# Bank reassignment and reordering of the W1 centring and W2 weight sums in the first MoE stage, with PE warm-up matmuls around attention

A Trainium2 kernel in raw Bass, reviewed for correctness before it was run.

## The reference

~~~python
import numpy as np
import jax
import jax.numpy as jnp
def _softmax(x, axis=-1):
    return jax.nn.softmax(x, axis=axis)
def _gelu(x):
    return jax.nn.gelu(x, approximate=True)
def _silu(x):
    return jax.nn.silu(x)
def _sigmoid(x):
    return jax.nn.sigmoid(x)
def _layernorm(x, axis=-1, eps=1e-05):
    m = jnp.mean(x, axis=axis, keepdims=True)
    v = jnp.var(x, axis=axis, keepdims=True)
    return (x - m) / jnp.sqrt(v + eps)
def _scatter_add(tgt, idx, src, axis=0):
    return tgt.at[idx].add(src)
def _segment_sum(src, seg, n):
    return jax.ops.segment_sum(src, seg, n)
kernel_name = 'mk_macaron_d1_jaxref_r8_c78214'
def setup_inputs(seed: int=0):
    np.random.seed(seed)
    _w = jnp.asarray
    def _L0_attn_setup():
        import jax, jax.numpy as jnp
        import numpy as np
        import math
        DIM = 128
        NUM_HEADS = 8
        HEAD_DIM = DIM // NUM_HEADS // 2
        DEPTH = 6
        LAMBDA_INIT = 0.8 - 0.6 * math.exp(-0.3 * DEPTH)
        EPS = 1e-05
        key = jax.random.key(seed)
        ks = jax.random.split(key, 10)
        B, S = (2, 256)
        x = jax.random.normal(ks[0], (B, S, DIM), dtype=jnp.float32)
        sc = DIM ** (-0.5)
        Wq = jax.random.normal(ks[1], (DIM, DIM), dtype=jnp.float32) * sc
        Wk = jax.random.normal(ks[2], (DIM, DIM), dtype=jnp.float32) * sc
        Wv = jax.random.normal(ks[3], (DIM, DIM), dtype=jnp.float32) * sc
        Wo = jax.random.normal(ks[4], (DIM, DIM), dtype=jnp.float32) * sc
        lq1 = jax.random.normal(ks[5], (HEAD_DIM,), dtype=jnp.float32) * 0.1
        lk1 = jax.random.normal(ks[6], (HEAD_DIM,), dtype=jnp.float32) * 0.1
        lq2 = jax.random.normal(ks[7], (HEAD_DIM,), dtype=jnp.float32) * 0.1
        lk2 = jax.random.normal(ks[8], (HEAD_DIM,), dtype=jnp.float32) * 0.1
        return {'x': x, 'Wq': Wq, 'Wk': Wk, 'Wv': Wv, 'Wo': Wo, 'lq1': lq1, 'lk1': lk1, 'lq2': lq2, 'lk2': lk2}
    _L0_attn_in = _L0_attn_setup()
    def _L0_ffn_setup():
        import jax, jax.numpy as jnp
        import numpy as np
        E = 8
        K = 2
        D = 128
        F = 512
        EPS = 1e-05
        def _layernorm(h, g, b):
            mu = h.mean(axis=-1, keepdims=True)
            var = ((h - mu) ** 2).mean(axis=-1, keepdims=True)
            return (h - mu) * jax.lax.rsqrt(var + EPS) * g[:, None, :] + b[:, None, :]
        key = jax.random.key(seed)
        ks = jax.random.split(key, 8)
        B, S = (2, 256)
        x = jax.random.normal(ks[0], (B, S, D), dtype=jnp.float32)
        Wr = jax.random.normal(ks[1], (D, E), dtype=jnp.float32) / np.sqrt(D)
        br = jnp.zeros((E,), dtype=jnp.float32)
        W1 = jax.random.normal(ks[2], (E, D, F), dtype=jnp.float32) / np.sqrt(D)
        b1 = jnp.zeros((E, F), dtype=jnp.float32)
        g1 = jnp.ones((E, F), dtype=jnp.float32)
        be1 = jnp.zeros((E, F), dtype=jnp.float32)
        W2 = jax.random.normal(ks[3], (E, F, D), dtype=jnp.float32) / np.sqrt(F)
        b2 = jnp.zeros((E, D), dtype=jnp.float32)
        g2 = jnp.ones((E, D), dtype=jnp.float32)
        be2 = jnp.zeros((E, D), dtype=jnp.float32)
        return {'x': x, 'Wr': Wr, 'br': br, 'W1': W1, 'b1': b1, 'g1': g1, 'be1': be1, 'W2': W2, 'b2': b2, 'g2': g2, 'be2': be2}
    _L0_ffn_in = _L0_ffn_setup()
    _d = {'L0_attn_x': _L0_attn_in['x'], 'L0_attn_Wq': _L0_attn_in['Wq'], 'L0_attn_Wk': _L0_attn_in['Wk'], 'L0_attn_Wv': _L0_attn_in['Wv'], 'L0_attn_Wo': _L0_attn_in['Wo'], 'L0_attn_lq1': _L0_attn_in['lq1'], 'L0_attn_lk1': _L0_attn_in['lk1'], 'L0_attn_lq2': _L0_attn_in['lq2'], 'L0_attn_lk2': _L0_attn_in['lk2'], 'L0_ffn_Wr': _L0_ffn_in['Wr'], 'L0_ffn_br': _L0_ffn_in['br'], 'L0_ffn_W1': _L0_ffn_in['W1'], 'L0_ffn_b1': _L0_ffn_in['b1'], 'L0_ffn_g1': _L0_ffn_in['g1'], 'L0_ffn_be1': _L0_ffn_in['be1'], 'L0_ffn_W2': _L0_ffn_in['W2'], 'L0_ffn_b2': _L0_ffn_in['b2'], 'L0_ffn_g2': _L0_ffn_in['g2'], 'L0_ffn_be2': _L0_ffn_in['be2']}
    _x0 = _d['L0_attn_x']
    _d['L0_attn_x'] = jax.random.normal(jax.random.fold_in(jax.random.key(seed), 1), (8, 256, 128), dtype=_x0.dtype)
    del _x0
    return _d
def reference(L0_attn_x, L0_attn_Wq, L0_attn_Wk, L0_attn_Wv, L0_attn_Wo, L0_attn_lq1, L0_attn_lk1, L0_attn_lq2, L0_attn_lk2, L0_ffn_Wr, L0_ffn_br, L0_ffn_W1, L0_ffn_b1, L0_ffn_g1, L0_ffn_be1, L0_ffn_W2, L0_ffn_b2, L0_ffn_g2, L0_ffn_be2):
    def _L0_attn_ref(x, Wq, Wk, Wv, Wo, lq1, lk1, lq2, lk2):
        import jax, jax.numpy as jnp
        import numpy as np
        import math
        DIM = 128
        NUM_HEADS = 8
        HEAD_DIM = DIM // NUM_HEADS // 2
        DEPTH = 6
        LAMBDA_INIT = 0.8 - 0.6 * math.exp(-0.3 * DEPTH)
        EPS = 1e-05
        B, S, D = x.shape
        H, hd = (NUM_HEADS, HEAD_DIM)
        scaling = hd ** (-0.5)
        q = (x @ Wq.T).reshape(B, S, 2 * H, hd).transpose(0, 2, 1, 3) * scaling
        k = (x @ Wk.T).reshape(B, S, 2 * H, hd).transpose(0, 2, 1, 3)
        v = (x @ Wv.T).reshape(B, S, H, 2 * hd).transpose(0, 2, 1, 3)
        scores = jnp.einsum('bhqd,bhkd->bhqk', q, k)
        scores = jnp.nan_to_num(scores)
        causal = jnp.triu(jnp.full((S, S), -jnp.inf, dtype=scores.dtype), 1)
        attn = jax.nn.softmax(scores + causal, axis=-1)
        lam1 = jnp.exp(jnp.sum(lq1 * lk1))
        lam2 = jnp.exp(jnp.sum(lq2 * lk2))
        lam = lam1 - lam2 + LAMBDA_INIT
        attn = attn.reshape(B, H, 2, S, S)
        w = attn[:, :, 0] - lam * attn[:, :, 1]
        o = jnp.einsum('bhqk,bhkd->bhqd', w, v)
        o = o * jax.lax.rsqrt(jnp.mean(o * o, axis=-1, keepdims=True) + EPS)
        o = o * (1.0 - LAMBDA_INIT)
        o = o.transpose(0, 2, 1, 3).reshape(B, S, H * 2 * hd)
        return o @ Wo.T
    def _L0_ffn_ref(x, Wr, br, W1, b1, g1, be1, W2, b2, g2, be2):
        import jax, jax.numpy as jnp
        import numpy as np
        E = 8
        K = 2
        D = 128
        F = 512
        EPS = 1e-05
        def _layernorm(h, g, b):
            mu = h.mean(axis=-1, keepdims=True)
            var = ((h - mu) ** 2).mean(axis=-1, keepdims=True)
            return (h - mu) * jax.lax.rsqrt(var + EPS) * g[:, None, :] + b[:, None, :]
        B, S, _ = x.shape
        xt = x.reshape(-1, D)
        logits = xt @ Wr + br
        p = jax.nn.softmax(logits, axis=-1)
        probs, idx = jax.lax.top_k(p, K)
        probs = probs / probs.sum(axis=-1, keepdims=True)
        h = jnp.einsum('td,edf->etf', xt, W1) + b1[:, None, :]
        h = _layernorm(jax.nn.relu(h), g1, be1)
        y = jnp.einsum('etf,efd->etd', h, W2) + b2[:, None, :]
        y = _layernorm(jax.nn.relu(y), g2, be2)
        gate = (jax.nn.one_hot(idx, E, dtype=x.dtype) * probs[..., None]).sum(axis=1)
        out = jnp.einsum('te,etd->td', gate, y)
        return out.reshape(B, S, D)
    x = L0_attn_x
    x = x + 0.5 * _L0_ffn_ref(_layernorm(x, axis=-1), L0_ffn_Wr, L0_ffn_br, L0_ffn_W1, L0_ffn_b1, L0_ffn_g1, L0_ffn_be1, L0_ffn_W2, L0_ffn_b2, L0_ffn_g2, L0_ffn_be2)
    x = x + _L0_attn_ref(_layernorm(x, axis=-1), L0_attn_Wq, L0_attn_Wk, L0_attn_Wv, L0_attn_Wo, L0_attn_lq1, L0_attn_lk1, L0_attn_lq2, L0_attn_lk2)
    x = x + 0.5 * _L0_ffn_ref(_layernorm(x, axis=-1), L0_ffn_Wr, L0_ffn_br, L0_ffn_W1, L0_ffn_b1, L0_ffn_g1, L0_ffn_be1, L0_ffn_W2, L0_ffn_b2, L0_ffn_g2, L0_ffn_be2)
    return x
_drawn_inputs = setup_inputs
def setup_inputs(seed=0):
    import zlib
    import numpy as np
    out = dict(_drawn_inputs(seed))
    spreads = {'L0_ffn_br': (0.0, 0.1),
     'L0_ffn_b1': (0.0, 0.1),
     'L0_ffn_g1': (1.0, 0.2),
     'L0_ffn_be1': (0.0, 0.1),
     'L0_ffn_b2': (0.0, 0.1),
     'L0_ffn_g2': (1.0, 0.2),
     'L0_ffn_be2': (0.0, 0.1)}
    factors = {'L0_attn_lq1': 3.871, 'L0_attn_lk1': 3.058}
    for name, (base, spread) in spreads.items():
        noise = np.random.default_rng([zlib.crc32(name.encode()), seed]).standard_normal(out[name].shape)
        drawn = base * np.exp(spread * noise) if base else spread * noise
        out[name] = jnp.asarray(drawn.astype(out[name].dtype))
    for name, factor in factors.items():
        out[name] = (out[name] * factor).astype(out[name].dtype)
    return out
~~~

## The kernel before

This version passed the check below.

Parts that the change does not touch are left out, as marked.

~~~python
from contextlib import ExitStack
import math
import concourse.bass as bass
from concourse import mybir
F32 = mybir.dt.float32
BF16 = mybir.dt.bfloat16
I32 = mybir.dt.int32
U32 = mybir.dt.uint32
ALU = mybir.AluOpType
ACT = mybir.ActivationFunctionType
X = mybir.AxisListType.X
P = 128
BATCH, SEQ, DIM = 8, 256, 128
TOK = BATCH * SEQ
TT = TOK // P
NE, TOPK, FF = 8, 2, 512
FC = FF // P
SLOT_TILES = TOPK * TOK // P + NE - 1
PAIRS = (SLOT_TILES + 1) // 2
EPS = 1e-5
BIG = 3.0e38
HEADS, HD, SUB = 8, 8, 16
VD = DIM // HEADS
SLOTS, MAXSLOT = 8, 6
LAMBDA_INIT = 0.8 - 0.6 * math.exp(-0.3 * 6)
GUARD = 2.0 ** 60
A_STEPS, B_STEPS, D_STEPS = 8, 3, 5
PACK = 8
YBASE = TOPK * TT
# ... lines 30 to 48 left out
def build(nc, x, Wq, Wk, Wv, Wo, lq1, lk1, lq2, lk2, Wr, br, W1, b1, g1, be1, W2, b2, g2, be2, out, stages=("f1", "at", "f2")):
    with ExitStack() as ctx:
        def sb(name, shape, dt=F32):
            return ctx.enter_context(nc.sbuf_tensor(name, shape, dt))
        def sem(name):
            return ctx.enter_context(nc.semaphore(name))
        banks = ctx.enter_context(nc.psum_tensor("bank", [P, 8, 512], F32))
        bank = [banks[:, i, :] for i in range(8)]
        quad = banks[:, 3:7, :]
        xn_dram = nc.dram_tensor("xn_scratch", [TOK, DIM], F32).ap()
        y_dram = nc.dram_tensor("y_scratch", [YBASE + TOPK * TOK + 40 * P, DIM], F32).ap()
        xs = sb("xs", [P, TT, DIM])
        xn = sb("xn", [P, TT, DIM])
        w1s = sb("w1s", [P, NE * FF])
        early = sb("early", [P, HEADS * 2 * 3 * P])
        w2s = early[:, 0:NE * FC * DIM].rearrange("p (a c d) -> p a c d", a=NE, c=FC)
        w2c = sb("w2c", [P, NE * FC * DIM])
        wrs = sb("wrs", [P, NE])
        rows = early[0:96, 5632:5632 + P]
        cols = sb("cols", [P, 96])
        wmix = early[:, 4096:4096 + NE * DIM]
        axn = sb("axn", [P, 2, DIM])
        sel17 = axn
        mask16 = sb("mask16", [16, NE])
        b2p = sb("b2p", [P, NE * DIM])
        g2b = sb("g2b", [P, NE * DIM])
        be2r = sb("be2r", [NE, DIM])
        be2p = sb("be2p", [P, DIM])
        rep8 = sb("rep8", [NE, P])
        own_t = sb("own_t", [P, TT])
        be2x = sb("be2x", [P, TT, DIM])
        gmix = sb("gmix", [P, TOPK, TT, NE])
        gsum = sb("gsum", [P, TT * NE])
        gsT = sb("gsT", [P, P])
        brb = sb("brb", [P, NE])
        b1lo = sb("b1lo", [32, P])
        b1hi = sb("b1hi", [32, 3, P], BF16)
        b1p = sb("b1p", [3, NE * FF], BF16)
        ident = sb("ident", [P, P])
        ones = sb("ones", [P, P])
        iota_rep = sb("iota_rep", [P, P, 8], BF16)
        tcol16 = sb("tcol16", [P, TOPK * TT], BF16)
        ones16 = sb("ones16", [P, P], BF16)
        before = sb("before", [P, P], BF16)
        eps_c = sb("eps_c", [P, 1])
        e_lt = sb("e_lt", [P, NE, NE])
        first_w = sb("first_w", [P, NE])
        lo_iota = sb("lo_iota", [P, P])
        tile_iota = sb("tile_iota", [P, 48])
        row_id = sb("row_id", [P, 1])
        spare = sb("spare", [P, 40])
        xnT = sb("xnT", [P, 2, 4, P])
        stats = sb("stats", [P, TT, 6])
        mv = sb("mv", [P, TT, 2])
        sdev = sb("sdev", [P, TT])
        rstd = sb("rstd", [P, TT])
# ... lines 105 to 221 left out
        A = {n: sem(f"at_{n}") for n in a_names}
# ... lines 223 to 227 left out
        N_IDENT, N_REP, N_EPS, N_MASK, N_CENTER, NCONST = 1, 2, 3, 5, 6, 18
        NMASK = 18
        LOADED = [(0, 0), (4 * 16, 4 * 16, 0, 0)]
# ... lines 231 to 286 left out
        def logit_bank(h, first):
            return bank[(2, 5)[h] if first else (5, 6)[h]]
        def own_rows(act, h):
            act.wait_ge(s_wmix, h + 1)
            for a in range(4):
                e = 4 * h + a
                last = act.activation(wmix[0:16, e * DIM:(e + 1) * DIM], bank[6 + h][0:16, a * DIM:(a + 1) * DIM], ACT.Copy,
                                      scale=mask16[:, e:e + 1])
            last.then_inc(s_mixed, 1)
        def own_bias(act, a, b):
            for t in range(a, b):
                last = act.activation(be2x[:, t, :], be2p[:], ACT.Copy, scale=own_t[:, t:t + 1])
            last.then_inc(s_be2x, 1)
        def moe_scalar(act, S, first):
# ... lines 301 to 305 left out
            if first:
                deviations(0, 4)
                for g in range(1, 4):
                    deviations(4 * g, 4 * g + 4)
                    turned_rows(act, S, g - 1, first)
                    if g == 1:
                        act.wait_ge(s_cols, 1)
                        act.copy(cols[:], bank[6][:, 0:96]).then_inc(s_colc, 1)
                        act.wait_ge(s_cols, 2)
                        act.copy(be2p[:], bank[7][:, 0:DIM]).then_inc(s_colc, 1)
            else:
                deviations(TT - 2, TT)
            turned_rows(act, S, 3, first)
            if first:
                hidden_weights_back(act, range(0, 3))
                act.wait_ge(s_ld_w2, 16)
                w2g = w2c[:].rearrange("p (a d) -> p a d", d=DIM)
                w2v = w2s[:].rearrange("p a c d -> p (a c) d")
                def scaled(h):
                    for a in range(16 * h, 16 * h + 16):
                        last = act.activation(w2g[:, a, :], w2v[:, a, :], ACT.Copy, scale=cols[:, a:a + 1])
                    last.then_inc(s_w2g, 1)
                scaled(0)
                hidden_weights_back(act, range(3, 6))
                scaled(1)
            act.wait_ge(S["top"], 1)
            act.activation(gden[:], mw[:], ACT.Exp).then_inc(S["gexp"], 1)
            if first:
                act.wait_ge(A["lam"], 1)
                act.activation(lam_e[:], lam_s[:], ACT.Exp).then_inc(A["lame"], 1)
                hidden_weights_back(act, range(6, 8))
                act.wait_ge(A["wT"], 1)
                for j, scale in ((0, HD ** -0.5), (3, 1.0 - LAMBDA_INIT)):
                    act.activation(wqkvo[:, j], bank[2][:, j * P:(j + 1) * P], ACT.Copy, scale=scale)
                act.copy(wqkvo[:, 1:3], bank[2][:, P:3 * P].rearrange("p (a b) -> p a b", a=2)).then_inc(A["wTc"], 1)
                act.wait_ge(s_const, NCONST)
                own_rows(act, 0)
            act.wait_ge(S["gTp"], 1)
            act.copy(gsT[:], bank[5][:, 0:P]).then_inc(S["gTc"], 1)
            def copy_xT(m, u, k=2):
                act.wait_ge(S["xTp"], m + 1)
                if not (isinstance(m, int) and m < 2):
                    act.wait_ge(S["h"], m - 1)
                act.activation(xT[:, u, 0:k, :], bank[0][:, 0:k * P].rearrange("p (j e) -> p j e", j=k), ACT.Copy, bias=1.0).then_inc(S["xTc"], 1)
            def relu(m, u, k=2):
                act.wait_ge(S["h"], m + 1)
                if not (isinstance(m, int) and m < 2):
                    act.wait_ge(S["hTp"], m - 1)
                    act.wait_ge(S["bn"], m - 1)
                act.activation(hh[:, u, 0:k, :], banks[:, 1 + 2 * u:1 + 2 * u + k, :], ACT.Relu).then_inc(S["relu"], 1)
            def sqrt1(m, u, k=2):
                act.wait_ge(S["mv1"], m + 1)
                act.activation(sd1[:, u, 0:k], mv1[:, u, 0:k, 1], ACT.Sqrt, bias=eps_c[:]).then_inc(S["sq1"], 1)
            def sqrt2(m, u, k=2):
                act.wait_ge(S["mv2"], m + 1)
                act.activation(sd2[:, u, 0:k], mv2[:, u, 0:k, 1], ACT.Sqrt, bias=eps_c[:]).then_inc(S["sq2"], 1)
            def finish(m, u, k=2):
                act.wait_ge(S["yz"], m + 1)
                if not (isinstance(m, int) and m < 2):
                    act.wait_ge(S[f"yst{u}"], (m - u) * 16)
                for j in range(k):
                    last = act.activation(yo[:, u, j, :], yz[:, u, j, :], ACT.Copy, scale=r2[:, u, j:j + 1])
                last.then_inc(S["yf"], 1)
            def body(n, u, kx=2, kh=2, k=2, lag=True):
                act.wait_ge(S["hTp"], n + 1)
                if not (isinstance(n, int) and n < 2):
                    act.wait_ge(S["A"], n - 1)
                act.copy(hT[:, u, 0:k, :], banks[:, 5:5 + k, :]).then_inc(S["hTc"], 1)
# ... lines 374 to 418 left out
        def logits(pe, S, g, first):
            pe.wait_ge(S["xnTc"], g + 1)
            for j in range(4):
                t = 4 * g + j
                last = pe.matmul(logit_bank(g // 2, first)[:, t * NE:(t + 1) * NE], turned_slot(g)[:, j, :], wrs[:], start=True, stop=True)
            last.then_inc(S["lgp"], 1)
        def moe_tensor(pe, S, first):
            def keep_warm(n, bk):
                for _ in range(n):
                    pe.matmul(bank[bk][:], ones16[:], iota_rep[:, 0:64, :].rearrange("p a b -> p (a b)"), start=True, stop=True)
            if first:
                turn_rows(pe, S, 0, first)
                pe.wait_ge(s_ld_w, 16 * 7)
                pe.wait_ge(s_const, N_REP)
                pe.transpose(bank[6][:, 0:96], rows, ident[0:96, 0:96]).then_inc(s_cols, 1)
                pe.matmul(bank[7][:, 0:DIM], rep8[:], be2r[:], start=True, stop=True).then_inc(s_cols, 1)
                for g in range(1, 4):
                    turn_rows(pe, S, g, first)
# ... lines 437 to 440 left out
            if first:
                hidden_weights(pe, range(0, 3))
            else:
                keep_warm(10, 7)
            pe.wait_ge(s_const, NCONST)
            pe.wait_ge(S["picked"], 1)
            pe.matmul(bank[3][:, 0:NE], before[:], picked[:, 0, :], start=True, stop=True)
            pe.matmul(bank[3][:, NE:TT * NE], before[:], picked[:, 1:TT, :], start=True, stop=False)
            for t in range(TT - 2, -1, -1):
                w = TT - 1 - t
                pe.matmul(bank[3][:, (t + 1) * NE:TT * NE].rearrange("p (a b) -> p a b", b=NE), ones16[:],
                          picked[:, t:t + 1, :].to_broadcast([P, w, NE]), start=False, stop=(t == 0),
                          skip_group_check=(t > 0))
            for t in range(TT):
                last = pe.matmul(bank[4][:, 0:NE], ones16[:], picked[:, t, :], start=(t == 0), stop=(t == TT - 1))
            last.then_inc(S["rankp"], 1)
            if first:
                hidden_weights(pe, range(3, 6))
            else:
                keep_warm(26, 5)
            for c in range(TOPK * TT):
                if c % 16 == 0:
                    pe.wait_ge(S["oh"], c // 16 + 1)
                last = pe.matmul(bank[5][:, 0:80], oh_lo[:, :, c], oh_hi[:, :, :, c].rearrange("p s e -> p (s e)"), start=(c == 0),
                                 stop=(c == TOPK * TT - 1))
            last.then_inc(S["slotp"], 1)
            if first:
                hidden_weights(pe, range(6, 8))
                pe.wait_ge(s_ld_a, 80)
                for j in range(4):
                    last = pe.transpose(bank[2][:, j * P:(j + 1) * P], wrow[:, j, :], ident[:])
                last.then_inc(A["wT"], 1)
                weight_sums(pe, 0, range(FC))
                weight_sums(pe, 1, range(FC))
                pe.wait_ge(s_mixed, 1)
                pe.matmul(bank[3][:], sel17[:, 0, :], wmix[:, 0:512], start=True, stop=True).then_inc(s_wmix, 1)
            else:
                keep_warm(14, 6)
            pe.wait_ge(S["gsum"], 1)
            pe.transpose(bank[5][:, 0:P], gsum[:], ident[:]).then_inc(S["gTp"], 1)
            pe.wait_ge(S["eid"], 1)
            def turn_x(m, i, u, k=2):
                if not (isinstance(m, int) and m == 0):
                    pe.wait_ge(S["xTc"], m)
                for j in range(k):
                    pe.wait_ge(S[f"xg{2 * u + j}"], i * 16 + 16)
                    last = pe.transpose(bank[0][:, j * P:j * P + P], xg[:, 2 * u + j, :], ident[:])
                last.then_inc(S["xTp"], 1)
            def hidden(m, u, es):
                pe.wait_ge(S["xTc"], m + 1)
                if not (isinstance(m, int) and m < 2):
                    pe.wait_ge(S["relu"], m - 1)
                for j, e in enumerate(es):
                    last = pe.matmul(bank[1 + 2 * u + j][:], xT[:, u, j, :], w1s[:, bass.ds(e * FF, FF)], start=True, stop=True)
                last.then_inc(S["h"], 1)
            def turn_h(n, u, k=2):
                pe.wait_ge(S["relu"], n + 1)
                if not (isinstance(n, int) and n == 0):
                    pe.wait_ge(S["hTc"], n)
                for j in range(k):
                    for c in range(FC):
                        last = pe.transpose(bank[5 + j][:, c * P:c * P + P], hh[:, u, j, c * P:(c + 1) * P], ident[:])
                last.then_inc(S["hTp"], 1)
            def second(n, u, es):
                pe.wait_ge(S["hTc"], n + 1)
                if not (isinstance(n, int) and n < 1):
                    pe.wait_ge(S["ya"], n)
                for j, e in enumerate(es):
                    for c in range(FC):
                        last = pe.matmul(bank[7][:, j * DIM:(j + 1) * DIM], hT[:, u, j, c * P:(c + 1) * P],
                                         w2c[:, bass.ds(e * (FC * DIM) + c * DIM, DIM)], start=(c == 0), stop=(c == FC - 1))
                last.then_inc(S["A"], 1)
            def body(n, i, u, e, kx=2, kh=2, k=2):
# ... lines 514 to 519 left out
            def shared_bias(q):
                pe.matmul(bank[BE2_BANKS[q]][:], gsT[:], be2x[:, 4 * q:4 * q + 4, :], start=True, stop=True).then_inc(S["be2"], 1)
            if first:
                pe.wait_ge(s_colc, 2 + NE - 1)
                turn_x(0, 0, 0)
                pe.wait_ge(s_mixed, 2)
                pe.matmul(bank[4][:], sel17[:, 0, :], wmix[:, 512:1024], start=True, stop=True).then_inc(s_wmix, 1)
                for h in range(2):
                    pe.matmul(bank[6 + h][:], sel17[:, 1, :], wmix[:, 512 * h:512 * h + 512], start=True, stop=True).then_inc(s_b2m, 1)
                pe.wait_ge(s_colc, 2 + NE)
                pe.wait_ge(A["wTc"], 1)
            else:
# ... lines 532 to 567 left out
        def row_stats(dve, S, a, b):
            for t in range(a, b):
                dve.bn_stats(stats[:, t, :], xs[:, t, :]).then_inc(S["lstep"], 1)
            for t in range(a, b):
                dve.wait_ge(S["lstep"], t + 1)
                dve.bn_aggr(mv[:, t, :], stats[:, t, :]).then_inc(S["mv"], 1)
        def row_norm(dve, S, step, a, b, n, root=True):
            dve.wait_ge(S["sd"], n)
            if root:
# ... lines 577 to 580 left out
        def moe_vector(dve, S, step, first):
            if first:
                dve.wait_ge(s_ld_x, 16)
            if first:
# ... lines 585 to 589 left out
                dve.wait_ge(s_brb, 16)
                dve.wait_ge(s_const, NCONST)
            else:
                row_stats(dve, S, TT - 2, TT)
# ... lines 594 to 675 left out
            PER = 4
# ... lines 677 to 746 left out
        PE_BATCHES = (2, 3, 6, 7)
        COMBINED = (4, 8, 9, 9, 13, 17, 18, 18)
# ... lines 749 to 759 left out
        def combine_tensor(pe, S):
            pe.wait_ge(s_diag, 2)
            for b in PE_BATCHES:
                pe.wait_ge(*loads(b, True))
                for t in (2 * b, 2 * b + 1):
                    for k in range(TOPK):
# ... lines 766 to 768 left out
        def combine_vector(dve, S):
            def weigh_rows(b, done):
                dve.wait_ge(*loads(b, True))
                for k in range(TOPK):
                    for t in (2 * b, 2 * b + 1):
# ... lines 774 to 799 left out
        def att_gpsimd(pool, S):
# ... lines 801 to 813 left out
            def turn(t, par):
                A_, B_, C_, D_ = stages_of(t)
# ... lines 816 to 824 left out
                if isinstance(t, int) and t == BATCH + 1:
                    F = sems["f2"]
# ... lines 827 to 831 left out
        def att_scalar(act):
            act.activation(spad[:], eps_c[:], ACT.Exp)
            def turn(t, par):
                A_, B_, C_, D_ = stages_of(t)
# ... lines 836 to 854 left out
                if isinstance(t, int) and t == BATCH + 2:
                    act.activation(spad[:], eps_c[:], ACT.Sqrt)
                    S = sems["f2"]
# ... lines 858 to 922 left out
            st(pool.tensor_scalar(jcol, jcol, 1.0, None, ALU.subtract))
            st(pool.tensor_scalar(first, jcol, 0.0, None, ALU.is_equal))
            st(pool.tensor_scalar(jback, first, 256.0, None, ALU.mult))
            st(pool.tensor_tensor(jback, jback, jcol, ALU.add))
            io, io64 = lo_iota[:], lo_iota[:, 0:64]
            st(pool.tensor_scalar(mlhs[:, 0, :], io, jcol, None, ALU.is_equal))
            st(pool.tensor_scalar(mrhs[:, 0, :], io64, jcol, -BIG, ALU.is_gt, ALU.mult))
            st(pool.tensor_scalar(mlhs[:, 1, :], io, 63.0, None, ALU.subtract))
            st(pool.tensor_scalar(mlhs[:, 1, :], mlhs[:, 1, :], jcol, None, ALU.is_equal))
            st(pool.tensor_scalar(mlhs[:, 1, 0:64], mlhs[:, 1, 0:64], first, None, ALU.max))
            st(pool.tensor_scalar(mrhs[:, 1, :], io64, jcol, -BIG, ALU.is_ge, ALU.mult))
            st(pool.tensor_scalar(mlhs[:, 2, :], io, jback, None, ALU.is_equal))
            st(pool.tensor_scalar(mlhs[:, 2, 64:P], mlhs[:, 2, 64:P], first, None, ALU.max))
            st(pool.tensor_scalar(mrhs[:, 2, :], io64, jback, -BIG, ALU.is_lt, ALU.mult))
            st(pool.tensor_scalar(mlhs[:, 3, :], io, 64.0, None, ALU.subtract))
            st(pool.tensor_scalar(mlhs[:, 3, :], mlhs[:, 3, :], jcol, None, ALU.is_equal))
            st(pool.tensor_scalar(mrhs[:, 3, :], io64, jcol, -BIG, ALU.is_lt, ALU.mult))
        def att_tensor(pe):
            pe.wait_ge(sems["f1"]["ya"], PAIRS)
            pe.wait_ge(s_mask, NMASK)
            def turn8(src, u, dst):
                for hp in range(HEADS):
                    last = pe.transpose(dst.bitcast(BF16)[:, hp * P:hp * P + P],
                                        src[:, u * SUB + 2 * hp:u * SUB + 2 * hp + 2].rearrange("p a s e -> p (a s e)"), ident16[:])
                return last
            def turn(t, par):
                A_, B_, C_, D_ = stages_of(t)
                b, c, d = t - 1, t - 2, t - 3
                kb, qb, kc, qc = kT[:, 1 - par], qT[:, 1 - par], kT[:, par], qT[:, par]
                def scores(n):
                    u, h0, per = (0, 8 * n, 4) if n < 2 else (1, 4 * (n - 2), 2)
                    w = (u + 1) * P
                    free = 1 if C_ else 2
                    if n >= free:
                        pe.wait_ge(A["smax"], b * 6 + n + 1 - free)
                    rows = [slice(64 * q, 64 * q + 64) for q in range(2)]
                    low = 5 if C_ or n % 2 == 0 else 3
                    both = [bank[low + q][:, 0:per * w].rearrange("p (a e) -> p a e", a=per) for q in range(2)]
                    for m in range(2):
                        for r, o in zip(rows, both):
                            pe.matmul(o[:, :, w - P + 64 * m:w - 64 + 64 * m], mlhs[r, m, :],
                                      mrhs[r, m, None, :].to_broadcast([64, per, 64]), start=(m == 0), stop=False)
                    for a in range(per):
                        hs = [(h, slice(64 * (h % 2), 64 * (h % 2) + MAXSLOT * HD), both[h % 2][:, a, :])
                              for h in (h0 + 2 * a, h0 + 2 * a + 1)]
                        if u:
                            for h, r, o in hs:
                                pe.matmul(o[:, 0:P], qb[r, h // 2, P:2 * P], kb[r, h // 2, 0:P], start=False, stop=False)
                        for h, r, o in hs:
                            last = pe.matmul(o[:, w - P:w], qb[r, h // 2, u * P:u * P + P], kb[r, h // 2, u * P:u * P + P],
                                             start=False, stop=(a == per - 1))
                    last.then_inc(A["s"], 1)
                def scores_t(g):
# ... lines 976 to 980 left out
                    for r, o in hs:
                        pe.matmul(o, sel[r:r + 64, g:g + 1].to_broadcast([64, P]), mxT[r:r + 64, :], start=True, stop=False)
                    for m in range(2):
                        for r, o in hs:
# ... lines 985 to 1024 left out
                for g in range(1, HEADS + 1):
# ... lines 1026 to 1038 left out
                        turn8(k6, 0, bank[2][:]).then_inc(A["kTp"], 1)
                    if C_ and g in (4, 8):
                        values(g // 8)
                    if A_ and g == 8:
                        if B_:
                            pe.wait_ge(A["smax"], b * 6 + 6)
                        turn8(q6, 0, bank[5][:]).then_inc(A["qTp"], 1)
                        turn8(k6, 1, bank[6][:]).then_inc(A["kTp"], 1)
                    if A_ and g == 1:
                        pe.wait_ge(A["xn"], t + 1)
                        for u in range(2):
                            last = pe.transpose(bank[7][:, u * P:u * P + P], axn[:, u, :], ident[:])
                        last.then_inc(A["xTp"], 1)
                    if A_ and g in (2, 3):
                        u = g - 2
                        if u == 0:
                            pe.wait_ge(A["xTc"], t + 1)
                        pe.matmul(bank[(7, 2)[u]][:, 0:3 * DIM], axT[:, u * P:u * P + P], wqkvo[:, 0:3, :], start=True, stop=True).then_inc(A["proj"], 1)
                    if isinstance(t, int) and t == BATCH + 2 and g == 4:
                        S = sems["f2"]
                        for r in range(3):
                            turn_rows(pe, S, r, False)
                        for r in range(3):
                            logits(pe, S, r, False)
                    if D_ and g == 5:
                        if A_:
                            pe.wait_ge(A["vc"], t * 2 + 2)
                        pe.wait_ge(A["onorm"], d + 1)
                        for u in range(2):
                            last = pe.transpose(bank[7][:, u * P:u * P + P], od[:, u].rearrange("p a e -> p (a e)"), ident[:])
                        last.then_inc(A["oTp"], 1)
                    if D_ and g == 6:
                        pe.wait_ge(A["oTc"], d + 1)
                        for u in range(2):
                            last = pe.matmul(bank[7][:, (2 + u) * P:(3 + u) * P], oT[:, u * P:u * P + P], wqkvo[:, 3, :], start=True, stop=True)
                        last.then_inc(A["res"], 1)
            turns(pe, turn)
        def att_vector(dve, step):
            a_step, b_step, d_step = (LoopSteps(dve, A[n]) for n in ("astep", "bstep", "dstep"))
            def early_combine(b):
                S = sems["f1"]
                dve.wait_ge(*loads(b, False))
                for k in range(TOPK):
                    for t in range(2 * b, 2 * b + 2):
# ... lines 1083 to 1174 left out
            def turn(t, par):
                A_, B_, C_, D_ = stages_of(t)
# ... lines 1177 to 1183 left out
                F = sems["f2"]
# ... lines 1185 to 1195 left out
                if A_:
                    norm(t)
                if isinstance(t, int) and t == 0:
                    early_combine(1)
                if B_:
# ... lines 1201 to 1208 left out
                if last_turns[0]:
                    row_norm(dve, F, step, 0, TT - 4, 2, root=False)
                if last_turns[1]:
                    row_norm(dve, F, step, TT - 4, TT - 2, 3)
# ... lines 1213 to 1218 left out
                if B_:
                    row_max(b, 4)
                if A_:
                    pieces(t)
                if D_:
                    residual(d)
                if B_:
                    row_max(b, 5)
                    max_parts(b)
                if A_:
                    assert a_step.n == A_STEPS, a_step.n
                if B_:
                    assert b_step.n == B_STEPS, b_step.n
                if D_:
                    assert d_step.n == D_STEPS + (isinstance(t, int) and t == BATCH + 2), d_step.n
            turns(dve, turn)
            dve.wait_ge(A["x2"], BATCH)
        def bias_parts(pool, st):
            pool.wait_ge(s_ld_w, 16 * 7)
            st(pool.tensor_copy(b1hi[:, 0, :], b1s))
            st(pool.tensor_tensor(b1lo[:], b1s, b1hi[:, 0, :], ALU.subtract))
            st(pool.tensor_copy(b1hi[:, 1, :], b1lo[:]))
            st(pool.tensor_tensor(b1lo[:], b1lo[:], b1hi[:, 1, :], ALU.subtract))
            st(pool.tensor_copy(b1hi[:, 2, :], b1lo[:]))
            for j in range(3):
                pool.dma_start(b1p[j:j + 1, :], b1hi[:, j, :]).then_inc(s_b1d, 16)
        def hidden_weights(pe, experts_):
            pe.wait_ge(s_const, N_CENTER)
            pe.wait_ge(s_ld_w1, 16)
            pe.wait_ge(s_b1d, 48)
            for e in experts_:
                if e >= 4:
                    pe.wait_ge(s_colc, 2 + e - 3)
                b = bank[W1_BANKS[e % 4]]
                pe.matmul(b[:], cmat, w1s[:, e * FF:(e + 1) * FF], start=True, stop=False)
                pe.matmul(b[:], ones16[0:3, :], b1p[:, e * FF:(e + 1) * FF], start=False, stop=True).then_inc(s_cols, 1)
        def hidden_weights_back(act, experts_):
            for e in experts_:
                act.wait_ge(s_cols, 2 + e + 1)
                act.activation(w1s[:, e * FF:(e + 1) * FF], bank[W1_BANKS[e % 4]][:], ACT.Copy, scale=1.0 / P).then_inc(s_colc, 1)
        W1_BANKS = (6, 7, 0, 1)
        def center_weights(dve, step):
            dve.wait_ge(s_bc, 16)
            w2cv = w2c[:].rearrange("p (a c d) -> p a c d", a=NE, c=FC)
            for h in range(2):
                dve.wait_ge(s_wmix, 3 + h)
                dve.wait_ge(s_w2g, h + 1)
                for a in range(4):
                    e = 4 * h + a
                    last = dve.tensor_tensor(w2cv[:, e], w2cv[:, e],
                                             bank[3 + h][:, None, a * DIM:(a + 1) * DIM].to_broadcast([P, FC, DIM]), ALU.subtract)
                last.then_inc(s_w2c, 1)
        def weight_sums(pe, h, chunks):
            pe.wait_ge(s_colc, 2 + 5 + h)
            pe.wait_ge(s_ld_w2, 16)
            for c in chunks:
                last = pe.matmul(bank[6 + h][0:16, :].rearrange("p (a d) -> p a d", d=DIM), cols[:, c:c + 61:4], w2s[:, 4 * h:4 * h + 4, c, :],
                                 start=(c == 0), stop=(c == FC - 1))
            if c == FC - 1:
                last.then_inc(s_wmix, 1)
        b1s = early[0:32, 5760:5760 + P]
        hold = sb("hold", [1, 2])
        spad = sb("spad", [P, 1])
        gpad = sb("gpad", [1, 2])
        @block.sync
        def _(sp):
            sp.dma_start(xs[:], x.rearrange("b (u p) d -> p (b u) d", p=P)).then_inc(s_ld_x, 16)
            sp.dma_start(wrs[:], Wr).then_inc(s_ld_w, 16)
            sp.dma_start(rows[0:32, :], g1.rearrange("a (c p) -> (a c) p", p=P)).then_inc(s_ld_w, 16)
            sp.dma_start(rows[32:64, :], be1.rearrange("a (c p) -> (a c) p", p=P)).then_inc(s_ld_w, 16)
            sp.dma_start(rows[64:96, :], b1.rearrange("a (c p) -> (a c) p", p=P)).then_inc(s_ld_w, 16)
            sp.dma_start(b1s, b1.rearrange("a (c p) -> (a c) p", p=P)).then_inc(s_ld_w, 16)
            sp.wait_ge(s_const, N_IDENT)
            sp.dma_start(wmix[16:17, :], b2.rearrange("(o a) d -> o (a d)", o=1)).then_inc(s_ld_w, 16)
            sp.dma_start(be2r[:], be2).then_inc(s_ld_w, 16)
            sp.dma_start(w1s[:].rearrange("p (a f) -> p a f", a=NE), W1.rearrange("a p f -> p a f")).then_inc(s_ld_w1, 16)
            sp.dma_start(w2s[:].rearrange("p a c d -> p (a c) d"), W2.rearrange("a (c p) d -> p (a c) d", p=P)).then_inc(s_ld_w2, 16)
            for j, w in enumerate((Wq, Wk, Wv, Wo)):
# ... lines 1297 to 1301 left out
        def _(pool):
# ... lines 1303 to 1305 left out
            pool.affine_select(out=ident[:], in_=ones[:], compare_op=ALU.is_equal, fill=0.0, base=0,
                               pattern=[[-1, P]], channel_multiplier=1).then_inc(s_const, 1)
            pool.wait_ge(s_const, N_IDENT)
            pool.tensor_copy(rep8[:].rearrange("p (t a) -> p t a", a=NE), ident[0:NE, None, 0:NE].to_broadcast([NE, TT, NE])).then_inc(s_const, 1)
            pool.memset(eps_c[:], EPS).then_inc(s_const, 1)
            pool.dma_start(brb[:], br.rearrange("(o a) -> o a", o=1).to_broadcast([P, NE])).then_inc(s_brb, 16)
            pool.dma_start(g2b[:], g2.rearrange("(o a) d -> o (a d)", o=1).to_broadcast([P, NE * DIM])).then_inc(s_bc, 16)
# ... lines 1313 to 1317 left out
            pool.affine_select(out=sel17[:, 1, :], in_=sel17[:, 1, :], compare_op=ALU.is_ge, fill=0.0, base=-NE,
                               pattern=[[0, P]], channel_multiplier=1).then_inc(s_const, 1)
            pool.tensor_tensor(mask16[:], ident[0:16, 0:NE], ident[0:16, NE:2 * NE], ALU.add).then_inc(s_const, 1)
            pool.tensor_scalar(cmat, ident[:], float(P), -1.0, ALU.mult, ALU.add).then_inc(s_const, 1)
            st(pool.memset(ones16[:], 1.0))
            pool.affine_select(out=before[:], in_=ones16[:], compare_op=ALU.is_gt, fill=0.0, base=0,
                               pattern=[[1, P]], channel_multiplier=-1).then_inc(s_const, 1)
            st(pool.memset(e_lt[:], 1.0))
            pool.affine_select(out=e_lt[:], in_=e_lt[:], compare_op=ALU.is_gt, fill=0.0, base=0,
                               pattern=[[1, NE], [-1, NE]], channel_multiplier=0).then_inc(s_const, 1)
            io = dict(channel_multiplier=0, allow_small_or_imprecise_dtypes=True)
            pool.iota(first_w[:], pattern=[[-1, NE]], base=NE, **io).then_inc(s_const, 1)
            st(pool.iota(lo_iota[:], pattern=[[1, P]], base=0, **io))
            st(pool.iota(tcol[:], pattern=[[1, TOPK], [TOPK, TT]], base=0, **io))
            pool.iota(tile_iota[:], pattern=[[1, 48]], base=0, **io).then_inc(s_const, 1)
            pool.iota(spare[:], pattern=[[P, 40]], base=YBASE + TOPK * TOK, channel_multiplier=1, allow_small_or_imprecise_dtypes=True).then_inc(s_const, 1)
            pool.iota(row_id[:], pattern=[[0, 1]], base=1, channel_multiplier=1, allow_small_or_imprecise_dtypes=True).then_inc(s_const, 1)
            pool.tensor_copy(iota_rep[:], lo_iota[:, :, None].to_broadcast([P, P, 8])).then_inc(s_const, 1)
            pool.tensor_copy(tcol16[:], tcol[:]).then_inc(s_const, 1)
            pool.tensor_copy(ident16[:], ident[:]).then_inc(s_const, 1)
            pool.memset(neg_half[:], -0.5).then_inc(s_const, 1)
            st(pool.affine_select(out=own_t[:], in_=ones[:, 0:TT], compare_op=ALU.is_ge, fill=0.0, base=0,
                                  pattern=[[-NE, TT]], channel_multiplier=1))
            pool.affine_select(out=own_t[:], in_=own_t[:], compare_op=ALU.is_ge, fill=0.0, base=NE - 1,
                               pattern=[[NE, TT]], channel_multiplier=-1).then_inc(s_const, 1)
            bias_parts(pool, st)
            st(pool.memset(q6[:].bitcast(F32), 0.0))
# ... lines 1345 to 1352 left out
            st(pool.memset(vaug[:], 0.0))
            pool.memset(vaug[:, :, :, :, VD:VD + 1], 1.0).then_inc(s_const, 1)
            pool.wait_ge(s_const, NCONST)
            mask_factors(pool)
            for j, w in enumerate((lq1, lk1, lq2, lk2)):
# ... lines 1358 to 1364 left out
        def _(act):
            act.wait_ge(s_const, N_EPS)
            for k in stages:
                att_scalar(act) if k == "at" else moe_scalar(act, sems[k], k == stages[0])
        @block.tensor
        def _(pe):
            pe.wait_ge(s_const, N_IDENT)
            for _ in range(30):
                pe.matmul(bank[5][:, 0:P], ones[:], ones[:], start=True, stop=True)
# ... lines 1374 to 1382 left out
_INS = ['L0_attn_x', 'L0_attn_Wq', 'L0_attn_Wk', 'L0_attn_Wv', 'L0_attn_Wo', 'L0_attn_lq1', 'L0_attn_lk1',
        'L0_attn_lq2', 'L0_attn_lk2', 'L0_ffn_Wr', 'L0_ffn_br', 'L0_ffn_W1', 'L0_ffn_b1', 'L0_ffn_g1',
        'L0_ffn_be1', 'L0_ffn_W2', 'L0_ffn_b2', 'L0_ffn_g2', 'L0_ffn_be2']
STAGES = ("f1", "at", "f2")
def kernel(**inputs):
# ... lines 1388 to 1393 left out
    for name in _INS:
        a = _np.ascontiguousarray(inputs[name])
        arrays[f"in_{name}_dram"] = a
        args.append(nc.dram_tensor(f"in_{name}_dram", a.shape, _mybir.dt.from_np(a.dtype), kind="ExternalInput").ap())
    args.append(nc.dram_tensor("out_0_dram", (BATCH, SEQ, DIM), F32, kind="ExternalOutput").ap())
# ... lines 1399 to 1402 left out
~~~

## The change

The W1 centring matmuls move from banks 6, 7, 0 and 1 to a rotation over banks 0, 1 and 2. This leaves banks 6 and 7 free, so the W2 weight sums can be issued earlier, the first half between the rank and slot work, and ScalarE can build the first half of `wmix` sooner. The bias matmul becomes a full 128-row contraction over a zero-padded `b1p`. Dummy matmuls into bank 3 keep the PE clock warm as attention starts.

~~~diff
--- before.py
+++ after.py
@@ -82,9 +82,9 @@
         gsT = sb("gsT", [P, P])
         brb = sb("brb", [P, NE])
         b1lo = sb("b1lo", [32, P])
         b1hi = sb("b1hi", [32, 3, P], BF16)
-        b1p = sb("b1p", [3, NE * FF], BF16)
+        b1p = sb("b1p", [P, NE * FF], BF16)
         ident = sb("ident", [P, P])
         ones = sb("ones", [P, P])
         iota_rep = sb("iota_rep", [P, P, 8], BF16)
         tcol16 = sb("tcol16", [P, TOPK * TT], BF16)
@@ -332,15 +332,15 @@
             act.activation(gden[:], mw[:], ACT.Exp).then_inc(S["gexp"], 1)
             if first:
                 act.wait_ge(A["lam"], 1)
                 act.activation(lam_e[:], lam_s[:], ACT.Exp).then_inc(A["lame"], 1)
+                act.wait_ge(s_const, NCONST)
+                own_rows(act, 0)
                 hidden_weights_back(act, range(6, 8))
                 act.wait_ge(A["wT"], 1)
                 for j, scale in ((0, HD ** -0.5), (3, 1.0 - LAMBDA_INIT)):
                     act.activation(wqkvo[:, j], bank[2][:, j * P:(j + 1) * P], ACT.Copy, scale=scale)
                 act.copy(wqkvo[:, 1:3], bank[2][:, P:3 * P].rearrange("p (a b) -> p a b", a=2)).then_inc(A["wTc"], 1)
-                act.wait_ge(s_const, NCONST)
-                own_rows(act, 0)
             act.wait_ge(S["gTp"], 1)
             act.copy(gsT[:], bank[5][:, 0:P]).then_inc(S["gTc"], 1)
             def copy_xT(m, u, k=2):
                 act.wait_ge(S["xTp"], m + 1)
@@ -455,8 +455,9 @@
                 last = pe.matmul(bank[4][:, 0:NE], ones16[:], picked[:, t, :], start=(t == 0), stop=(t == TT - 1))
             last.then_inc(S["rankp"], 1)
             if first:
                 hidden_weights(pe, range(3, 6))
+                weight_sums(pe, 0, range(FC))
             else:
                 keep_warm(26, 5)
             for c in range(TOPK * TT):
                 if c % 16 == 0:
@@ -465,14 +466,14 @@
                                  stop=(c == TOPK * TT - 1))
             last.then_inc(S["slotp"], 1)
             if first:
                 hidden_weights(pe, range(6, 8))
+                weight_sums(pe, 1, range(FC))
+                pe.wait_ge(s_colc, 2 + 6)
                 pe.wait_ge(s_ld_a, 80)
                 for j in range(4):
                     last = pe.transpose(bank[2][:, j * P:(j + 1) * P], wrow[:, j, :], ident[:])
                 last.then_inc(A["wT"], 1)
-                weight_sums(pe, 0, range(FC))
-                weight_sums(pe, 1, range(FC))
                 pe.wait_ge(s_mixed, 1)
                 pe.matmul(bank[3][:], sel17[:, 0, :], wmix[:, 0:512], start=True, stop=True).then_inc(s_wmix, 1)
             else:
                 keep_warm(14, 6)
@@ -937,10 +938,14 @@
             st(pool.tensor_scalar(mlhs[:, 3, :], io, 64.0, None, ALU.subtract))
             st(pool.tensor_scalar(mlhs[:, 3, :], mlhs[:, 3, :], jcol, None, ALU.is_equal))
             st(pool.tensor_scalar(mrhs[:, 3, :], io64, jcol, -BIG, ALU.is_lt, ALU.mult))
         def att_tensor(pe):
+            def keep_warm(n):
+                for _ in range(n):
+                    pe.matmul(bank[3][:], ones16[:], iota_rep[:, 0:64, :].rearrange("p a b -> p (a b)"), start=True, stop=True)
             pe.wait_ge(sems["f1"]["ya"], PAIRS)
             pe.wait_ge(s_mask, NMASK)
+            keep_warm(47)
             def turn8(src, u, dst):
                 for hp in range(HEADS):
                     last = pe.transpose(dst.bitcast(BF16)[:, hp * P:hp * P + P],
                                         src[:, u * SUB + 2 * hp:u * SUB + 2 * hp + 2].rearrange("p a s e -> p (a s e)"), ident16[:])
@@ -1053,8 +1058,10 @@
                         u = g - 2
                         if u == 0:
                             pe.wait_ge(A["xTc"], t + 1)
                         pe.matmul(bank[(7, 2)[u]][:, 0:3 * DIM], axT[:, u * P:u * P + P], wqkvo[:, 0:3, :], start=True, stop=True).then_inc(A["proj"], 1)
+                    if isinstance(t, int) and t == 0 and g == 4:
+                        keep_warm(18)
                     if isinstance(t, int) and t == BATCH + 2 and g == 4:
                         S = sems["f2"]
                         for r in range(3):
                             turn_rows(pe, S, r, False)
@@ -1233,8 +1240,9 @@
                     assert d_step.n == D_STEPS + (isinstance(t, int) and t == BATCH + 2), d_step.n
             turns(dve, turn)
             dve.wait_ge(A["x2"], BATCH)
         def bias_parts(pool, st):
+            st(pool.memset(b1p[:].bitcast(F32), 0.0))
             pool.wait_ge(s_ld_w, 16 * 7)
             st(pool.tensor_copy(b1hi[:, 0, :], b1s))
             st(pool.tensor_tensor(b1lo[:], b1s, b1hi[:, 0, :], ALU.subtract))
             st(pool.tensor_copy(b1hi[:, 1, :], b1lo[:]))
@@ -1246,18 +1254,17 @@
             pe.wait_ge(s_const, N_CENTER)
             pe.wait_ge(s_ld_w1, 16)
             pe.wait_ge(s_b1d, 48)
             for e in experts_:
-                if e >= 4:
-                    pe.wait_ge(s_colc, 2 + e - 3)
-                b = bank[W1_BANKS[e % 4]]
+                if e >= 3:
+                    pe.wait_ge(s_colc, 2 + e - 2)
+                b = bank[e % 3]
                 pe.matmul(b[:], cmat, w1s[:, e * FF:(e + 1) * FF], start=True, stop=False)
-                pe.matmul(b[:], ones16[0:3, :], b1p[:, e * FF:(e + 1) * FF], start=False, stop=True).then_inc(s_cols, 1)
+                pe.matmul(b[:], ones16[:], b1p[:, e * FF:(e + 1) * FF], start=False, stop=True).then_inc(s_cols, 1)
         def hidden_weights_back(act, experts_):
             for e in experts_:
                 act.wait_ge(s_cols, 2 + e + 1)
-                act.activation(w1s[:, e * FF:(e + 1) * FF], bank[W1_BANKS[e % 4]][:], ACT.Copy, scale=1.0 / P).then_inc(s_colc, 1)
-        W1_BANKS = (6, 7, 0, 1)
+                act.activation(w1s[:, e * FF:(e + 1) * FF], bank[e % 3][:], ACT.Copy, scale=1.0 / P).then_inc(s_colc, 1)
         def center_weights(dve, step):
             dve.wait_ge(s_bc, 16)
             w2cv = w2c[:].rearrange("p (a c d) -> p a c d", a=NE, c=FC)
             for h in range(2):
@@ -1268,9 +1275,9 @@
                     last = dve.tensor_tensor(w2cv[:, e], w2cv[:, e],
                                              bank[3 + h][:, None, a * DIM:(a + 1) * DIM].to_broadcast([P, FC, DIM]), ALU.subtract)
                 last.then_inc(s_w2c, 1)
         def weight_sums(pe, h, chunks):
-            pe.wait_ge(s_colc, 2 + 5 + h)
+            pe.wait_ge(s_colc, 2)
             pe.wait_ge(s_ld_w2, 16)
             for c in chunks:
                 last = pe.matmul(bank[6 + h][0:16, :].rearrange("p (a d) -> p a d", d=DIM), cols[:, c:c + 61:4], w2s[:, 4 * h:4 * h + 4, c, :],
                                  start=(c == 0), stop=(c == FC - 1))
~~~

## The check

The check is the build for the chip, then a run in the instruction-level simulator with its race detector on. The run must end, and the outputs must be finite and agree with the reference within bounds. The ways it can end:

A. it passes
B. a data race: two accesses to the same memory (SBUF, PSUM or DRAM) that nothing orders, a PSUM bank conflict among them
C. a semaphore race: a wait that different increments can meet, or an increment or clear that is not ordered with a wait and can change what the wait sees
D. deadlock or hang: instructions wait on each other for ever, whether the build finds the cycle, the simulator stops, or the run times out
E. NaN or inf turns up in an output or on the way
F. wrong values: finite, but they differ from the reference by more than the check allows
G. a read of memory that was never written or still holds another tile's data, or an access out of bounds
H. the build refuses the kernel: no space, an operand or instruction that the hardware rules do not allow, or a check of the builder such as low-precision accumulation
I. the chip stops the program with an error

## The review, before the run

**Bank 2, first use (least trusted).** `logit_bank` is unchanged: `bank[(2, 5)[h] if first else (5, 6)[h]]`. In the first stage, `logits` for g = 0 and 1 therefore leave tiles 0..7 in bank 2, columns 0..63. VectorE must read them there to add `brb` and pick experts.

PE next runs `hidden_weights(pe, range(0, 3))`, now with `b = bank[e % 3]`. At e = 2 it writes all 512 columns of bank 2 with start=True. The old table `(6, 7, 0, 1)` put e = 2 in bank 0 and never touched bank 2.

What precedes that write on PE:
- `s_const` at N_CENTER (6) and `s_b1d` at 48 come from Pool and its DMAs. `s_ld_w1` comes from a load.
- The new guard `if e >= 3` skips e = 2. It would only cover ScalarE's reads anyway.
- `xnTc` at 4 proves that ScalarE copied the turned rows, and so that VectorE normalised them.
- The first visible wait on VectorE's routing is `pe.wait_ge(S["picked"], 1)`, which comes after these three experts.

VectorE waits `s_brb` and `s_const` at NCONST (18) after its row-normalisation block, so its logit read follows those waits. Pool reaches 18 only after `bias_parts` and several memsets. PE needs only `bias_parts` and its DMAs, so the overwrite may even come first and corrupt routing. The order is missing either way. Same-bank access by two engines is also a collision under the Trainium skill's "PSUM — Partial Sum Buffer" page. The four omitted PE lines look like logits calls and the else branch. A hidden VectorE wait there, or a logit read before the last normalisation, is the main escape.

**Bank 2, later uses.** e = 5 waits `s_colc` ≥ 5, which is e = 2 copied back. The wT transposes wait `2 + 6` = 8, which is e = 5 copied back. The main loop waits `wTc`. Safe.

**Banks 0 and 1.** e = 3, 4, 6, 7 wait `s_colc` ≥ 4 - 1 = 3, 4, 6, 7, and each value matches the copy-back of e - 3. `turn_x(0, 0, 0)` waits 9, so e = 6 has left bank 0. The later wait for 10 covers e = 7 in bank 1. Any earlier turned rows there are covered by `xnTc`. Safe.

**Banks 6 and 7.** `weight_sums` waits `s_colc` ≥ 2, so `cols` is written and ScalarE has read both banks. The `b2m` matmuls wait `s_mixed` ≥ 2, after both `own_rows`. Safe.

**Deadlock.** `own_rows(act, 0)` needs `s_wmix` ≥ 1. PE signals it after experts 3..5, which need `s_colc` ≥ 5 at most, and ScalarE provides that earlier. Experts 6 and 7 need 6 and 7, given by copy-backs 3 and 4, also earlier. PE's wait for `s_mixed` 1 is then satisfiable. `s_wmix` still counts 1, 2, 3, 4. No cycle found.

**b1p.** The zero fill runs through `st` before the row DMAs, and PE waits `s_b1d` at 48. Rows 3..127 are zero, so a K = 128 product with `ones16` gives the same sum. The fp32 view has 2048 whole words. `ones16` is written before `bias_parts`, so it is covered too. Per-partition space is unchanged.

**Bank 3 warm-up.** `keep_warm(47)` runs right after `ya` ≥ PAIRS. The last ReLU reads are finished by then. If `BE2_BANKS` includes 3 (`quad` spans banks 3..6) and VectorE reads it after its last `ya` increment, this is a second unordered pair. The code that decides it is left out. `keep_warm(18)` falls in turn 0, where no scores are live.

**Numerics.** The warm-up results are never read. Centring arithmetic is unchanged.

Chances: A 0.17, B 0.71, C 0.01, D 0.03, E 0.01, F 0.04, G 0.01, H 0.01, I 0.01.
Forecast: B.

## The result

The version failed with a data race.

~~~text
PsumBankConflict: PSUM bank conflict (core 0): PE WRITE(bank) and the earlier DVE READ(bank) both use PSUM bank 2, partitions 0-31, and nothing orders them: the earlier instruction is DVE instruction #53 and engine PE is only synchronized with DVE instructions through #52. Two engines may not access one 2048-byte PSUM bank within the same 32-partition quadrant at the same time, reads included and whether or not their bytes overlap (here partitions 0-127 on DVE and 0-127 on PE): the bank is one single-ported RAM per partition and the hardware does not arbitrate. On trn2 the NEFF runs to completion and NRT reports TRAINIUM_NC_ERROR_TYPE_PSUM_COLLISION (NRT_EXEC_COMPLETED_WITH_ERR, code 1004), a colliding read can return corrupted data and a colliding Activation or DVE write is mostly dropped; measured for every pairing of a PE write, an Activation read or write and a DVE read or write in one block, clean across quadrants and across banks. Order the two with a semaphore wait, or put them on different banks. (neuron-cc's scheduler fences such pairs, in a pass concourse does not run; Tile serializes the accesses to each PSUM bank.)
Prior Instruction I-5620 : DVE TensorTensor wait:S[f1_lgp]>=2 out=[dt.float32@lg_set:[[128, 128], [1, 64]]] in=[dt.float32@bank_set+1024:[[4096, 128], [1, 64]], dt.float32@brb_set:[[8, 128], [0, 8], [1, 8]]] op=AluOpType.add  update:S[s_dve]++1
Current Instruction I-1954 :  PE Matmult out=[dt.float32@bank_set+1024:[[4096, 128], [1, 512]]] in=[dt.float32@w1s_set+1024:[[4096, 128], [1, 512]], dt.float32@hT_set+512:[[2048, 128], [1, 128]]] start_tensor_calc=True stop_tensor_calc=False tile_size=(128, 128) tile_position=(0, 0) 
~~~

## The repair

A later version passed the same check. Against the failing version:

~~~diff
--- before.py
+++ after.py
@@ -461,20 +461,20 @@
                 keep_warm(26, 5)
             for c in range(TOPK * TT):
                 if c % 16 == 0:
                     pe.wait_ge(S["oh"], c // 16 + 1)
                 last = pe.matmul(bank[5][:, 0:80], oh_lo[:, :, c], oh_hi[:, :, :, c].rearrange("p s e -> p (s e)"), start=(c == 0),
                                  stop=(c == TOPK * TT - 1))
             last.then_inc(S["slotp"], 1)
             if first:
                 hidden_weights(pe, range(6, 8))
+                pe.wait_ge(s_colc, 2 + 6)
                 weight_sums(pe, 1, range(FC))
-                pe.wait_ge(s_colc, 2 + 6)
                 pe.wait_ge(s_ld_a, 80)
                 for j in range(4):
                     last = pe.transpose(bank[2][:, j * P:(j + 1) * P], wrow[:, j, :], ident[:])
                 last.then_inc(A["wT"], 1)
                 pe.wait_ge(s_mixed, 1)
                 pe.matmul(bank[3][:], sel17[:, 0, :], wmix[:, 0:512], start=True, stop=True).then_inc(s_wmix, 1)
             else:
                 keep_warm(14, 6)
             pe.wait_ge(S["gsum"], 1)
@@ -1251,25 +1251,26 @@
             for j in range(3):
                 pool.dma_start(b1p[j:j + 1, :], b1hi[:, j, :]).then_inc(s_b1d, 16)
         def hidden_weights(pe, experts_):
             pe.wait_ge(s_const, N_CENTER)
             pe.wait_ge(s_ld_w1, 16)
             pe.wait_ge(s_b1d, 48)
             for e in experts_:
                 if e >= 3:
                     pe.wait_ge(s_colc, 2 + e - 2)
-                b = bank[e % 3]
+                b = bank[W1_BANKS[e % 3]]
                 pe.matmul(b[:], cmat, w1s[:, e * FF:(e + 1) * FF], start=True, stop=False)
                 pe.matmul(b[:], ones16[:], b1p[:, e * FF:(e + 1) * FF], start=False, stop=True).then_inc(s_cols, 1)
         def hidden_weights_back(act, experts_):
             for e in experts_:
                 act.wait_ge(s_cols, 2 + e + 1)
-                act.activation(w1s[:, e * FF:(e + 1) * FF], bank[e % 3][:], ACT.Copy, scale=1.0 / P).then_inc(s_colc, 1)
+                act.activation(w1s[:, e * FF:(e + 1) * FF], bank[W1_BANKS[e % 3]][:], ACT.Copy, scale=1.0 / P).then_inc(s_colc, 1)
+        W1_BANKS = (0, 1, 7)
         def center_weights(dve, step):
             dve.wait_ge(s_bc, 16)
             w2cv = w2c[:].rearrange("p (a c d) -> p a c d", a=NE, c=FC)
             for h in range(2):
                 dve.wait_ge(s_wmix, 3 + h)
                 dve.wait_ge(s_w2g, h + 1)
                 for a in range(4):
                     e = 4 * h + a
                     last = dve.tensor_tensor(w2cv[:, e], w2cv[:, e],
~~~

## Which parts matter

Each of these was run through the same check:

- only the part of the repair at lines 470 to 471 (from `weight_sums(pe, 1, range(FC))`) of the failing version: failed with a data race, as before
- only the part of the repair at lines 1266 to 1266 (from `act.activation(w1s[:, e * FF:(e + 1) * FF], bank[e % 3][:], ACT.Copy, `) of the failing version: failed with a data race, as before
- the repair without its part at lines 470 to 471 (from `weight_sums(pe, 1, range(FC))`) of the failing version: failed with a data race ("PsumBankConflict: PSUM bank conflict (core 0): PE WRITE(bank) and the earlier Activation READ(bank) both use PSUM bank 7, partitions 0-31, and nothing orders them: the earlier instruction is Activation instruction #33 and engine PE is only synchronized with Activation instructions through #32. Two engines may not access one 2048-byte PSUM bank within the same 32-partition quadrant at the same time, reads included and whether or not their bytes overlap (here partitions 0-127 on Activation and 0-15 on PE): the bank is one single-ported RAM per partition an")
- the repair without its part at lines 1260 to 1260 (from `b = bank[e % 3]`) of the failing version: failed with a data race, as before

## Why

**The fault.** The change replaces `b = bank[W1_BANKS[e % 4]]`, whose table was `(6, 7, 0, 1)`, with `b = bank[e % 3]`. Expert 2 moves from bank 0 to bank 2. In the first stage that bank still holds router logits: `return bank[(2, 5)[h] if first else (5, 6)[h]]` gives bank 2 for groups 0 and 1. Those are tiles 0..7, at 8 columns each, so columns 0..63.

**How the message arises.** The tool's operands name both sides:
- The prior instruction is a VectorE add that waits `f1_lgp>=2`, so both logit groups have been written. It reads 64 columns at `bank_set+1024` with `brb`. A bank has 512 fp32 values, so offset 1024 is the start of bank 2.
- The current instruction is a PE matmul that reads `w1s_set+1024` and writes 512 columns at `bank_set+1024`. Since `e * FF` = 1024 with FF = 512, this is e = 2. `start_tensor_calc=True stop_tensor_calc=False` marks the `cmat` matmul.

The wait on `f1_lgp` orders logit write before logit read. Nothing orders that read before the next write to the bank. Before its loop `hidden_weights` waits on `s_const`, `s_ld_w1` and `s_b1d`, none of which VectorE's logit read raises. `if e >= 3` skips e = 2, and `s_colc` counts ScalarE copies in any case. `pe.wait_ge(S["picked"], 1)` stands after these three experts. The tool agrees: PE knows VectorE only through #52, and the read is #53.

**What the repair does.** `W1_BANKS = (0, 1, 7)` on both the PE side and the ScalarE side sends experts 2 and 5 to bank 7, away from the logits. With that in place the bank 2 message is gone, even when the wait is not moved. Leaving out line 1260 keeps the PE write in bank 2, and the run fails as before. Changing only the ScalarE side also fails as before.

The moved wait serves the new bank. `weight_sums(pe, 1, ...)` writes `bank[6 + h][0:16, :]`, which is bank 7, and ScalarE reads expert 5 there. `s_colc` is 2 after `cols` and `be2p` and gains one per expert, so expert 5's copy-back brings it to 8. Expert 7 waits `2 + e - 2` = 7, which proves only expert 4. The sums themselves wait only for 2. Without the moved wait, the run reports a bank 7 conflict with ScalarE #33 while PE knows #32, over partitions 0-15 on PE. `pe.wait_ge(s_colc, 2 + 6)` ahead of the sums closes that one-step gap. In the failing version the move was not needed, because bank 7 held no centring result. Applied alone it fails as before.

Both parts cure real conflicts. One separates the banks, and the other adds true order. The wait still precedes the wT transposes into bank 2.

**What has nothing to do with it.** The 128-row `b1p`, its zero fill, the full `ones16` operand, the earlier `own_rows(act, 0)` and both `keep_warm` calls are untouched by the repair, and that version passes.

**Not settled.** Line 1260 alone was not run. Keeping bank 2 and making PE wait for VectorE's logit read before expert 2 is another possible cure, not run. The runs do not show whether the failing version's numbers were wrong; in the simulated order the read came first.

## On a chip

Yes, if the two overlap in time: the Trainium skill's "PSUM — Partial Sum Buffer" page measured a TensorE write overlapping a VectorE read of the same bank and quadrant, with status 1004 and mostly wrong data on the reading side. By the code, a matmul that ran wholly before the read would replace the logits of tiles 0..7 with expert 2's centring result, not yet scaled by `1.0 / P`; one that ran wholly after it would do that read no harm. Which of these timings a chip would show is not run.

## The review in hindsight

The review was right in letter, bank and instruction pair. The deciding step was to evaluate both index expressions: "At e = 2 it writes all 512 columns of bank 2 with start=True", set against `logit_bank` leaving tiles 0..7 in that bank. It then listed what PE had waited on and saw that "The new guard `if e >= 3` skips e = 2. It would only cover ScalarE's reads anyway." The tool's offsets (`w1s_set+1024`, `bank_set+1024`, 64 columns read) confirm each number.

Its remark that "the overwrite may even come first" was a possibility. In the simulated run the VectorE read came first, and the missing order alone was enough to fail. Its second suspicion, the bank 3 warm-up against `BE2_BANKS`, is answered by the repair, which keeps `keep_warm(47)` unchanged and passes.

## What to carry to other kernels

When a change gives matmuls a new set of PSUM banks, list the last access that each other engine makes to a bank before its first new use, and find the wait that the writer takes on it; do the same for the next writer of the bank after its last new use. A guard that protects a rotation against its own evacuating engine says nothing about another engine's leftover read, unless the evacuating engine had itself waited for that read before the copy that the guard counts, and often skips the first trip round. Moving to a different bank needs the same list again: here the replacement bank, 7, needed a wait one count higher than the rotation already gave.
